# A change to a kernel

A Trainium2 kernel in Tile. Each change is traced through the code before it is run; then its result is given, and at the end why.

## The inputs

From the reference program:

~~~python
kernel_name = 'mk_conv_attn_hybrid_d4_conv_nhwc128_9c205d'
~~~

The reference program's inputs, by name, type and shape:

~~~text
x: float32 [8, 56, 56, 128]
L0_conv_w_in: float32 [128, 128]
L0_conv_b_in: float32 [128]
L0_conv_dw_w: float32 [128, 1, 3, 3]
L0_conv_dw_b: float32 [128]
L0_conv_bn_g: float32 [128]
L0_conv_bn_b: float32 [128]
L0_conv_bn_m: float32 [128]
L0_conv_bn_v: float32 [128]
L0_conv_w_off: float32 [128, 72]
L0_conv_b_off: float32 [72]
L0_conv_w_msk: float32 [128, 36]
L0_conv_b_msk: float32 [36]
L0_conv_w_out: float32 [128, 128]
L0_conv_b_out: float32 [128]
L0_conv_ln1_g: float32 [128]
L0_conv_ln1_b: float32 [128]
L0_conv_w_fc1: float32 [128, 512]
L0_conv_b_fc1: float32 [512]
L0_conv_w_fc2: float32 [512, 128]
L0_conv_b_fc2: float32 [128]
L0_conv_ln2_g: float32 [128]
L0_conv_ln2_b: float32 [128]
L0_conv_gamma1: float32 [128]
L0_conv_gamma2: float32 [128]
L2_attn_W_k: float32 [128, 128]
L2_attn_W_q: float32 [128, 128]
L2_attn_W_v: float32 [128, 128]
L2_attn_W_o: float32 [128, 128]
L2_ffn_gate_w: float32 [64, 128]
L2_ffn_gate_b: float32 [64]
L2_ffn_weight1: float32 [64, 129, 512]
L2_ffn_weight2: float32 [64, 513, 128]
L3_attn_w_in: float32 [384, 128]
L3_attn_w_out: float32 [128, 128]
L3_attn_b_out: float32 [128]
L3_attn_ln_w: float32 [128]
L3_ffn_gate_w: float32 [64, 128]
L3_ffn_gate_b: float32 [64]
L3_ffn_weight1: float32 [64, 129, 512]
L3_ffn_weight2: float32 [64, 513, 128]
~~~

## The kernel

This version passes the check below. Parts that the changes do not touch are left out, as marked.

~~~python
from contextlib import ExitStack
import concourse.bass as bass
import concourse.tile as tile
from concourse import mybir
from concourse._compat import with_exitstack
from concourse.masks import make_identity
F32 = mybir.dt.float32
I32 = mybir.dt.int32
AF = mybir.ActivationFunctionType
ALU = mybir.AluOpType
AX = mybir.AxisListType
PSUM = bass.MemoryType.PSUM
DRAM = bass.MemoryType.DRAM
NB, IH, IW, C = 8, 56, 56, 128
S = IH * IW
T = 112
NT = S // T
GT = 4
NG = NT // GT
QC = GT * T
KT = -(-S // 128)
PW = IW + 2
GRP, NP, CG = 4, 9, 32
GP = GRP * NP
# ... lines 25 to 28 left out
PH, PX, NX = 7, 4, 14
SW = PX + 4
KP = (PH + 4) * SW
R4 = 4 * C
WB, WCOLS, WSTEP, WITER, WEPS = 64, NB * S * C // 64, 9, 5, 0.01
WHALF = WCOLS // 2
HD, DK = 8, 16
H3, D3 = 4, 32
# ... lines 37 to 42 stand in the diff
    nc = tc.nc
    k = Consts()
    k.ident = pool.tile([128, 128], F32, name="ident")
    make_identity(nc, k.ident)
    k.eps = pool.tile([128, 1], F32, name="eps_col")
    nc.vector.memset(k.eps, EPS)
    k.mhalf = pool.tile([128, 32], F32, name="mhalf")
# ... lines 50 to 55 stand in the diff
    nc.sync.dma_start(t, ap.partition_broadcast(parts))
    return t
def col(nc, pool, ap, name):
    n = ap.shape[0] // 128
    t = pool.tile([128, n], F32, name=name)
    with nc.allow_non_contiguous_dma(reason="a small vector over the partitions"):
        nc.sync.dma_start(t, ap.rearrange("(n p) -> p n", p=128))
    return t
def norm_stats(nc, k, pool, x, n, tag):
    st = pool.tile([T, n, 6], F32, tag=tag + "st", name=tag + "st")
    mv = pool.tile([T, n, 2], F32, tag=tag + "mv", name=tag + "mv")
    rs = pool.tile([T, n], F32, tag=tag + "rs", name=tag + "rs")
    for i in range(n):
        nc.vector.bn_stats(st[:, i], x[:, i])
        nc.vector.bn_aggr(mv[:, i], st[:, i])
    nc.scalar.activation(rs, mv[:, :, 1], AF.Sqrt, bias=k.eps[:T])
    nc.vector.reciprocal(rs, rs)
    return mv, rs
def normalize(nc, out, x, mv, rs, i):
# ... lines 75 to 82 left out
def conv_layer(tc, k, x, w, z):
    nc = tc.nc
    n_batch = x.shape[0]
    with ExitStack() as ctx:
        cp = ctx.enter_context(tc.tile_pool(name="l0c", bufs=1))
        dp = ctx.enter_context(tc.tile_pool(name="l0d", bufs=1, space=DRAM))
# ... lines 89 to 94 left out
        q.w_in = cp.tile([C, C], F32, name="w_in")
# ... lines 96 to 98 left out
        q.w_out = cp.tile([C, C], F32, name="w_out")
        nc.sync.dma_start(q.w_out, w["w_out"])
        q.w1 = cp.tile([C, R4], F32, name="w1")
        nc.sync.dma_start(q.w1, w["w_fc1"])
        q.w2 = cp.tile([C, 4, C], F32, name="w2")
        nc.sync.dma_start(q.w2, w["w_fc2"].rearrange("(f p) c -> p f c", p=128))
        q.b1 = col(nc, cp, w["b_fc1"], "b1")
        q.b_out = col(nc, cp, w["b_out"], "b_out")
        q.b2 = col(nc, cp, w["b_fc2"], "b2")
# ... lines 108 to 118 left out
        with ExitStack() as pre:
            ip = pre.enter_context(tc.tile_pool(name="l0i", bufs=1))
# ... lines 121 to 200 left out
                acc = hp.tile([C, IH, IW], F32, name="acc")
# ... lines 202 to 209 left out
                hT = hp.tile([C, PH, PX, T // NX, NX], F32, name="hT")
# ... lines 211 to 268 left out
def advance(gens, n=1):
    for g in list(gens[:n]):
        try:
            next(g)
        except StopIteration:
            gens.remove(g)
def sample_near(tc, k, q, n_batch):
    nc = tc.nc
    with ExitStack() as ctx:
        bp = ctx.enter_context(tc.tile_pool(name="snb", bufs=1))
        op = ctx.enter_context(tc.tile_pool(name="sno", bufs=1))
        xp = ctx.enter_context(tc.tile_pool(name="snx", bufs=3))
        hp = ctx.enter_context(tc.tile_pool(name="snh", bufs=1))
        rp = ctx.enter_context(tc.tile_pool(name="snr", bufs=2))
        wp = ctx.enter_context(tc.tile_pool(name="snw", bufs=2))
        ps = ctx.enter_context(tc.tile_pool(name="sns", bufs=4, space=PSUM))
        pst = ctx.enter_context(tc.tile_pool(name="snt", bufs=2, space=PSUM))
        psp = ctx.enter_context(tc.tile_pool(name="snp", bufs=2, space=PSUM))
        WS = KP * GRP + SW * GRP - (PX - 1) * GRP
# ... lines 288 to 323 left out
                    pr = rp.tile([T, 2 * PX, 3, 3 * GRP], F32, name="pr")[:, : n_r * PX]
# ... lines 325 to 379 left out
        def drain(gens):
            while gens:
                advance(gens, len(gens))
        flight = []
# ... lines 384 to 404 left out
        drain(flight)
def token_norm(nc, k, wp, x, out):
    st = wp.tile([T, GT, 6], F32, name="st")
    mv = wp.tile([T, GT, 2], F32, name="mv")
    rs = wp.tile([T, GT], F32, name="rs")
    ms = wp.tile([T, GT], F32, name="ms")
# ... lines 411 to 458 left out
    nc.scalar.activation(mT, p, AF.Identity, bias=q.b2)
# ... lines 460 to 470 left out
        bp = ctx.enter_context(tc.tile_pool(name="sab", bufs=1))
        wp = ctx.enter_context(tc.tile_pool(name="saw", bufs=1))
        ps = ctx.enter_context(tc.tile_pool(name="sap", bufs=6, space=PSUM))
        idx = bp.tile([T, NT, GP], I32, name="idx")
        wt = bp.tile([T, NT, GP, 4], F32, name="wt4")
        with tc.tile_pool(name="sac", bufs=1) as tp:
            corner_table(tc, k, q, x, n, tp, ps)
        with tc.tile_pool(name="saa", bufs=1) as tp:
# ... lines 479 to 578 left out
    part = bp.tile([T, 1], I32, name="part")
    nc.gpsimd.iota(part, pattern=[[0, 1]], base=0, channel_multiplier=1)
    pf = bp.tile([T, 1], F32, name="pf")
    nc.vector.tensor_copy(pf, part)
    py = bp.tile([T, 1], F32, name="py")
# ... lines 584 to 612 left out
    at = bp.tile([T, 2, NT, GP], F32, name="at")
# ... lines 614 to 637 left out
    row = bp.tile([T, NT, GP], F32, name="row")
# ... lines 639 to 656 left out
    first = (0, -WHALF % WSTEP)
# ... lines 658 to 662 left out
        bp = ctx.enter_context(tc.tile_pool(name="l1b", bufs=1))
        wp = ctx.enter_context(tc.tile_pool(name="l1w", bufs=3))
        sp = ctx.enter_context(tc.tile_pool(name="l1s", bufs=2))
        ps = ctx.enter_context(tc.tile_pool(name="l1p", bufs=3, space=PSUM))
        ps1 = ctx.enter_context(tc.tile_pool(name="l1p1", bufs=1, space=PSUM))
        ps2 = ctx.enter_context(tc.tile_pool(name="l1p2", bufs=2, space=PSUM))
# ... lines 669 to 677 left out
        tot = bp.tile([2 * WB, 1], F32, name="tot")
# ... lines 679 to 717 left out
        mean = bp.tile([2 * WB, 1], F32, name="mean")
# ... lines 719 to 723 left out
        sq = bp.tile([WB, WB], F32, name="sq")
# ... lines 725 to 727 left out
        ones = bp.tile([WB, WB], F32, name="ones")
        nc.vector.memset(ones, 1.0)
        p = ps.tile([WB, 1], F32, tag="m", name="p_norm")
        nc.tensor.matmul(p, ones, ssum, start=True, stop=True)
# ... lines 732 to 758 left out
        both = bp.tile([2 * WB, 2 * WB], F32, name="both")
# ... lines 760 to 783 left out
def load_tokens(nc, dst, src):
    nc.sync.dma_start(dst, src.rearrange("(t p) c -> p t c", p=T))
def norm_and_transpose(nc, k, pool, ps, tag, x, xn, xT):
    mv, rs = norm_stats(nc, k, pool, x, NT, "nt")
# ... lines 788 to 803 left out
    n_b = yv.shape[1]
    with ExitStack() as ctx:
        cp = ctx.enter_context(tc.tile_pool(name="akc", bufs=1))
        bp = ctx.enter_context(tc.tile_pool(name="akb", bufs=2))
        ps = ctx.enter_context(tc.tile_pool(name="akp", bufs=6, space=PSUM))
# ... lines 809 to 821 left out
            mv = bp.tile([T, NT, 2], F32, name="mv")
            st = bp.tile([T, NT, 6], F32, name="st")
# ... lines 824 to 827 left out
            xT = bp.tile([C, S], F32, name="xT")
            for g in range(NG):
                xn = bp.tile([T, GT, C], F32, name="xn")
# ... lines 831 to 868 left out
            sq = bp.tile([128, 2 * KT * 4, DK], F32, name="sq", bufs=1)
            v = va.rearrange("p g t j d -> p (g t j) d")[:, :, :DK]
            nc.gpsimd.tensor_tensor(sq, v, v, ALU.mult)
            top = bp.tile([128, 2 * KT * 4], F32, name="top")
# ... lines 873 to 878 left out
        one = cp.tile([1, 1], F32, name="top_1")
        nc.vector.tensor_reduce(one, p, AX.X, ALU.max)
        p = ps.tile([128, 1], F32, tag="m", name="p_low")
        nc.tensor.matmul(p, k.ones, one, start=True, stop=True)
# ... lines 883 to 887 left out
    rs = pool.tile([T, n], F32, name="rs")
# ... lines 889 to 893 left out
    n_b = yv.shape[1]
    with ExitStack() as ctx:
        kp = ctx.enter_context(tc.tile_pool(name="atk", bufs=2))
        bp = ctx.enter_context(tc.tile_pool(name="atb", bufs=1))
        wp = ctx.enter_context(tc.tile_pool(name="atw", bufs=2))
        ep = ctx.enter_context(tc.tile_pool(name="ate", bufs=5))
# ... lines 900 to 902 left out
        parts = [(n, g) for n in range(n_b) for g in range(2)]
# ... lines 904 to 906 left out
        xn = bp.tile([T, NT, C], F32, name="xn")
        pr = bp.tile([E, S], F32, name="pr")
        sel = bp.tile([E, S], F32, name="sel")
        pooled = bp.tile([C, E], F32, name="pooled")
# ... lines 911 to 961 left out
            st = wp.tile([T, GT, 6], F32, name="st")
            mv = wp.tile([T, GT, 2], F32, name="mv")
# ... lines 964 to 971 left out
            xT = wp.tile([C, QC], F32, name="xT")
# ... lines 973 to 982 left out
        def choose(n):
            select_tokens(nc, wp, pr, sel)
            nc.sync.dma_start(sel_out[n], sel)
            yield
            yield
            yield
            for c in range(NG):
                p = psm.tile([T, GT, E], F32, tag="m", name="p_sel")
                for i in range(GT):
                    t = c * GT + i
                    nc.tensor.transpose(
                        p[:, i], sel[:, t * T : (t + 1) * T], k.ident[:E, :E]
                    )
                sT = wp.tile([T, GT, E], F32, name="sT")
                nc.vector.tensor_copy(sT, p)
                yield
                p = psm.tile([C, E], F32, tag="m", name="p_pool")
                for i in range(GT):
                    nc.tensor.matmul(
                        p, xn[:, c * GT + i], sT[:, i], start=(i == 0), stop=(i == GT - 1)
                    )
                if c == 0:
                    nc.vector.tensor_copy(pooled, p)
                else:
                    nc.vector.tensor_tensor(pooled, pooled, p, ALU.add)
                yield
            nc.sync.dma_start(pool_out[n], pooled)
# ... lines 1010 to 1045 left out
    n_b = yv.shape[1]
    with tc.For_i(0, n_b) as n:
        with tc.tile_pool(name="tok1", bufs=1) as tp:
# ... lines 1049 to 1091 left out
        bp = ctx.enter_context(tc.tile_pool(name="anb", bufs=1))
        wp = ctx.enter_context(tc.tile_pool(name="anw", bufs=3))
# ... lines 1094 to 1100 left out
        qT = bp.tile([128, S], F32, name="qT")
        nc.vector.tensor_scalar(qT, kT, w.one16, None, ALU.subtract)
        part = bp.tile([T, NT, 4, 4], F32, name="part")
        top = bp.tile([T, NT, 4, 32], F32, name="top")
# ... lines 1105 to 1169 left out
    top = wp.tile([E, 1], F32, name="top")
    nc.vector.tensor_reduce(top, pr, AX.X, ALU.max, negate=True)
    tot = wp.tile([E, 1], F32, name="tot")
    nc.scalar.activation(pr, pr, AF.Exp, bias=top, accum_out=tot)
    nc.vector.reciprocal(tot, tot)
    nc.vector.tensor_scalar(pr, pr, tot, None, ALU.mult)
    best = wp.tile([E, 8], F32, name="best")
    nc.vector.max(best, pr)
    nc.vector.match_replace(out=sel, in_to_replace=best, in_values=pr, imm_value=-1.0)
    nc.vector.scalar_tensor_tensor(sel, sel, 0.0, pr, ALU.is_lt, ALU.mult)
def route(tc, k, t_sb, gate_w, gate_b, pool_out, sel_out):
    nc = tc.nc
    with ExitStack() as ctx:
        bp = ctx.enter_context(tc.tile_pool(name="rtb", bufs=1))
        wp = ctx.enter_context(tc.tile_pool(name="rtw", bufs=2))
        ps = ctx.enter_context(tc.tile_pool(name="rtp", bufs=4, space=PSUM))
        ps1 = ctx.enter_context(tc.tile_pool(name="rtp1", bufs=1, space=PSUM))
        xn = bp.tile([T, NT, C], F32, name="xn")
        xT = bp.tile([C, S], F32, name="xT")
        norm_and_transpose(nc, k, wp, ps, "m", t_sb, xn, xT)
        pr = bp.tile([E, S], F32, name="pr")
        for c in range(NG):
            cols = slice(c * QC, (c + 1) * QC)
            p = ps.tile([E, QC], F32, tag="m", name="p_g")
            nc.tensor.matmul(p, gate_w, xT[:, cols], start=True, stop=True)
            nc.vector.tensor_scalar(pr[:, cols], p, gate_b, None, ALU.add)
        sel = bp.tile([E, S], F32, name="sel")
        select_tokens(nc, wp, pr, sel)
        nc.sync.dma_start(sel_out, sel)
        acc = ps1.tile([C, E], F32, name="acc")
        for g in range(NG):
            p = ps.tile([T, GT, E], F32, tag="m", name="p_sel")
            for i in range(GT):
                t = g * GT + i
                nc.tensor.transpose(
                    p[:, i], sel[:, t * T : (t + 1) * T], k.ident[:E, :E]
                )
            sT = wp.tile([T, GT, E], F32, name="sT")
            nc.scalar.copy(sT, p)
            for i in range(GT):
                t = g * GT + i
                nc.tensor.matmul(
                    acc, xn[:, t], sT[:, i], start=(t == 0), stop=(t == NT - 1)
                )
# ... lines 1214 to 1268 stand in the diff
        bp = ctx.enter_context(tc.tile_pool(name="spb", bufs=1))
        ps = ctx.enter_context(tc.tile_pool(name="spp", bufs=3, space=PSUM))
        sel = bp.tile([E, S], F32, name="sel")
        nc.sync.dma_start(sel, sel_in)
        oe = bp.tile([E, C], F32, name="oe")
        nc.scalar.dma_start(oe, out_in)
        for g in range(NG):
            p = ps.tile([T, GT, C], F32, tag="m", name="p_s")
            for i in range(GT):
                t = g * GT + i
                nc.tensor.matmul(
                    p[:, i], sel[:, t * T : (t + 1) * T], oe, start=True, stop=True
                )
            tiles = slice(g * GT, (g + 1) * GT)
            nc.vector.tensor_tensor(t_sb[:, tiles], t_sb[:, tiles], p, ALU.add)
def linear_context(tc, k, w, t_sb, xT_out, ctx_out, max_out):
    nc = tc.nc
    with ExitStack() as ctx:
        bp = ctx.enter_context(tc.tile_pool(name="lcb", bufs=1))
        wp = ctx.enter_context(tc.tile_pool(name="lcw", bufs=3))
        ps = ctx.enter_context(tc.tile_pool(name="lcp", bufs=4, space=PSUM))
        ps1 = ctx.enter_context(tc.tile_pool(name="lcp1", bufs=1, space=PSUM))
        xn = bp.tile([T, NT, C], F32, name="xn")
        xT = bp.tile([C, S], F32, name="xT")
        norm_and_transpose(nc, k, wp, ps, "m", t_sb, xn, xT)
        nc.sync.dma_start(xT_out, xT)
        part = bp.tile([C, NG], F32, name="part")
# ... lines 1296 to 1324 left out
def context_weights(tc, k, w, pool, ctx_in, max_in):
    nc = tc.nc
    n_b = ctx_in.shape[0]
    cw = pool.tile([C, C], F32, name="cw")
    with ExitStack() as ctx:
        bp = ctx.enter_context(tc.tile_pool(name="cwb", bufs=1))
        ps = ctx.enter_context(tc.tile_pool(name="cwp", bufs=1, space=PSUM))
        parts = bp.tile([C, n_b, C + 1], F32, name="parts")
        nc.sync.dma_start(parts, ctx_in.rearrange("n c e -> c n e"))
        tops = bp.tile([C, n_b], F32, name="tops")
        with nc.allow_non_contiguous_dma(reason="a few maxima of each channel"):
            nc.sync.dma_start(tops, max_in.rearrange("n c o -> c (n o)"))
        top = bp.tile([C, 1], F32, name="top")
        nc.vector.tensor_reduce(top, tops, AX.X, ALU.max, negate=True)
        nc.scalar.activation(tops, tops, AF.Exp, bias=top)
        tot = bp.tile([C, C + 1], F32, name="tot")
        nc.vector.memset(tot, 0.0)
        for b in range(n_b):
            nc.vector.scalar_tensor_tensor(
                tot, parts[:, b], tops[:, b : b + 1], tot, ALU.mult, ALU.add
            )
        den = bp.tile([C, 1], F32, name="den")
        nc.vector.reciprocal(den, tot[:, C : C + 1])
        blk = bp.tile([C, C], F32, name="blk")
        nc.vector.memset(blk, 0.0)
        for h in range(H3):
            r = slice(h * D3, (h + 1) * D3)
            nc.vector.tensor_scalar(
                blk[r, r], tot[r, r], den[r], 1.0 / (n_b * S), ALU.mult, ALU.mult
            )
        p = ps.tile([C, C], F32, name="p_blk")
        nc.tensor.transpose(p, blk, k.ident)
        blkT = bp.tile([C, C], F32, name="blkT")
        nc.vector.tensor_copy(blkT, p)
        p = ps.tile([C, C], F32, name="p_cw")
        nc.tensor.matmul(p, blkT, w.w_out, start=True, stop=True)
        nc.vector.tensor_copy(cw, p)
    return cw
def linear_attention(tc, k, w, cw, t_sb, xT_in):
    nc = tc.nc
    G = GT * H3
    with ExitStack() as ctx:
# ... lines 1367 to 1372 left out
        for g in range(NG):
# ... lines 1374 to 1391 left out
            qT = wp.tile([C, QC], F32, name="qT")
            transpose_group(nc, k, ps, "m", qT, q, nc.scalar.copy)
            p = ps.tile([T, GT, C], F32, tag="m", name="p_y")
            for i in range(GT):
                nc.tensor.matmul(
                    p[:, i], qT[:, i * T : (i + 1) * T], cw, start=True, stop=True
                )
            nc.vector.tensor_tensor(
                y[:, g * GT : (g + 1) * GT],
                p,
                w.b_out.unsqueeze(1).to_broadcast([T, GT, C]),
                ALU.add,
            )
        mv, rs = norm_stats(nc, k, bp, y, NT, "la")
        for t in range(NT):
            normalize(nc, y[:, t], y[:, t], mv, rs, t)
        nc.vector.tensor_tensor(
# ... lines 1409 to 1414 stand in the diff
    raw = pool.tile([128, m, 128], F32, name=name + "_raw")
    nc.sync.dma_start(raw, ap.rearrange("(m p) c -> p m c", p=128))
    for i in range(m):
        p = ps.tile([128, 128], F32, tag="tr", name="p_tr")
        nc.tensor.transpose(p, raw[:, i], k.ident)
        nc.vector.tensor_copy(t[:, i * 128 : (i + 1) * 128], p)
    return t
def gate_weights(nc, k, pool, ps, gate_w, gate_b, name):
    raw = pool.tile([E, C], F32, name=name + "_raw")
    nc.sync.dma_start(raw, gate_w)
    p = ps.tile([C, E], F32, tag="tr", name="p_tr")
# ... lines 1426 to 1434 stand in the diff
    n_b = out.shape[0]
    with ExitStack() as ctx:
        cp = ctx.enter_context(tc.tile_pool(name="tlc", bufs=1))
        dp = ctx.enter_context(tc.tile_pool(name="tld", bufs=1, space=DRAM))
        t_a = dp.tile([n_b, S, C], F32, name="t_a")
        t_b = dp.tile([n_b, S, C], F32, name="t_b")
        t_c = dp.tile([n_b, S, C], F32, name="t_c")
        kT_d = dp.tile([n_b, 2, 128, S], F32, name="kT_d")
        va_d = dp.tile([n_b, 2, 128, KT * 128], F32, name="va_d")
        xT_d = dp.tile([n_b, C, S], F32, name="xT_d")
        ctx_d = dp.tile([n_b, C, C + 1], F32, name="ctx_d")
        max_d = dp.tile([n_b, C, 1], F32, name="max_d")
        sel_d = [dp.tile([n_b, E, S], F32, name=f"sel_d{i}") for i in range(2)]
        pool_d = [dp.tile([n_b, C, E], F32, name=f"pool_d{i}") for i in range(2)]
        oe_d = [dp.tile([n_b, E, C], F32, name=f"oe_d{i}") for i in range(2)]
        w = Consts()
        with tc.tile_pool(name="tlp", bufs=2, space=PSUM) as ps:
            wkT = transposed(nc, k, cp, ps, a["L2_attn_W_k"], "wkT")
            w.wk = cp.tile([C, HD, 32], F32, name="wk")
# ... lines 1454 to 1456 left out
            )
            w.wv = wkT
            w.wo = transposed(nc, k, cp, ps, a["L2_attn_W_o"], "wo")
            w.w_in = transposed(nc, k, cp, ps, a["L3_attn_w_in"], "w_in")
            w.w_out = transposed(nc, k, cp, ps, a["L3_attn_w_out"], "w_out")
            gates = [
                gate_weights(
                    nc, k, cp, ps, a[f"L{i}_ffn_gate_w"], a[f"L{i}_ffn_gate_b"], f"gate{i}"
# ... lines 1465 to 1507 stand in the diff
    dp = ctx.enter_context(tc.tile_pool(name="between", bufs=1, space=DRAM))
    n_b = a["x"].shape[0]
    k = make_consts(tc, cp)
    z = dp.tile([IH, n_b, IW, C], F32, name="z")
    y = dp.tile([IH, n_b, IW, C], F32, name="y")
    w = {n.removeprefix("L0_conv_"): v for n, v in a.items() if n.startswith("L0_")}
    conv_layer(tc, k, a["x"], w, z)
    whiten_layer(tc, k, z, y)
    token_layers(tc, k, a, y, out.rearrange("n h w c -> n (h w) c"))
_L0 = [
    "w_in", "b_in", "dw_w", "dw_b", "bn_g", "bn_b", "bn_m", "bn_v", "w_off", "b_off",
    "w_msk", "b_msk", "w_out", "b_out", "ln1_g", "ln1_b", "w_fc1", "b_fc1", "w_fc2",
    "b_fc2", "ln2_g", "ln2_b", "gamma1", "gamma2",
]
_FFN = ["gate_w", "gate_b", "weight1", "weight2"]
# ... lines 1523 to 1530 left out
_OUT = ((NB, IH, IW, C), "float32")
# ... lines 1532 to 1551 left out
~~~

## The check

Each version is built for the chip and then run in the instruction-level simulator with its race detector on. The run must end, and the outputs must be finite and agree with the reference within bounds. A version can fail by a data race, a semaphore race, a deadlock, NaN or inf, wrong values, a read of memory that it has not written, or a refusal by the build. The simulator fills memory that was never written with NaN and refuses most reads of bytes that still belong to an earlier tile. Tile gives a tile its slot at its first write; tiles of one tag take their slots in the order in which the code first writes them, while other ready work may be reordered; a deadlock over slots is found when the kernel is built. The race detector takes semaphore waits and drains, with what follows from them, as order. Queue order serves between TensorE's matmuls and transposes, except in the row-tile case below; on another engine it does not order a compute instruction's write after an earlier compute instruction's read, whatever the distance. It also counts as data races, when nothing orders them, two engines on one PSUM bank and 32-partition quadrant, reads included; two matmuls from different row tiles of one tiling mode into one bank and quadrant; and two Pool instructions in which different Q7 cores both read or both write the same 16 partitions, the cores being counted from each operand's start partition. A wait on an engine's compute instruction covers its earlier compute instructions. Most reads of SBUF or PSUM bytes last written under another tensor's name are refused, padding included.

## Change 1, to the kernel above

~~~diff
--- before.py
+++ after.py
@@ -37,6 +37,8 @@
 E, HID, EG = 64, 512, 4
 EPS = 1e-5
 SMALL = 60.0
+BOUND = 40.0
+TG, NTT = 4, NB * S // 128
 class Consts:
     pass
 def make_consts(tc, pool):
@@ -50,6 +52,11 @@
     nc.vector.memset(k.mhalf, -0.5)
     k.ones = pool.tile([1, 128], F32, name="ones_row")
     nc.vector.memset(k.ones, 1.0)
+    k.ones_c = pool.tile([128, 1], F32, name="ones_col")
+    nc.vector.memset(k.ones_c, 1.0)
+    k.rows4 = pool.tile([EG, EG, 32], F32, name="rows4")
+    nc.vector.tensor_copy(k.rows4, k.ident[:EG, :EG].unsqueeze(2).to_broadcast([EG, EG, 32]))
+    k.rows4 = k.rows4.rearrange("p a b -> p (a b)")
     return k
 def row_bc(nc, pool, ap, parts, name):
     t = pool.tile([parts, ap.shape[-1]], F32, name=name)
@@ -1214,55 +1221,6 @@
         out = wp.tile([C, E], F32, name="pooled")
         nc.vector.tensor_copy(out, acc)
         nc.sync.dma_start(pool_out, out)
-def experts(tc, k, pooled, weight1, weight2, out):
-    nc = tc.nc
-    n_b = pooled.shape[0]
-    with ExitStack() as ctx:
-        cp = ctx.enter_context(tc.tile_pool(name="exc", bufs=1))
-        wp = ctx.enter_context(tc.tile_pool(name="exw", bufs=3))
-        ps = ctx.enter_context(tc.tile_pool(name="exp", bufs=2, space=PSUM))
-        x = cp.tile([C, n_b, E], F32, name="x")
-        nc.sync.dma_start(x, pooled.rearrange("n c e -> c n e"))
-        for e0 in range(0, E, EG):
-            es = slice(e0, e0 + EG)
-            w1 = wp.tile([C, EG, HID], F32, name="w1")
-            nc.sync.dma_start(w1, weight1[es, :C, :].rearrange("e d h -> d e h"))
-            b1 = wp.tile([1, EG, HID], F32, name="b1")
-            nc.scalar.dma_start(b1, weight1[es, C : C + 1, :].rearrange("e d h -> d e h"))
-            w2 = wp.tile([128, EG, 4, C], F32, name="w2")
-            for i in range(EG):
-                nc.sync.dma_start(
-                    w2[:, i],
-                    weight2[e0 + i, :HID, :].rearrange("(f p) o -> p f o", p=128),
-                )
-            b2 = wp.tile([1, EG, C], F32, name="b2")
-            nc.scalar.dma_start(
-                b2, weight2[es, HID : HID + 1, :].rearrange("e d o -> d e o")
-            )
-            p = ps.tile([128, EG, 4, n_b], F32, tag="h", name="p_h")
-            for i in range(EG):
-                for f in range(4):
-                    cols = slice(f * 128, (f + 1) * 128)
-                    nc.tensor.matmul(
-                        p[:, i, f], w1[:, i, cols], x[:, :, e0 + i], start=True, stop=False
-                    )
-                    nc.tensor.matmul(
-                        p[:, i, f], b1[:, i, cols], k.ones[:, :n_b], start=False, stop=True
-                    )
-            h = wp.tile([128, EG, 4, n_b], F32, name="h")
-            nc.scalar.activation(h, p, AF.Gelu)
-            p = ps.tile([n_b, EG, C], F32, tag="o", name="p_o")
-            for i in range(EG):
-                for f in range(4):
-                    nc.tensor.matmul(
-                        p[:, i], h[:, i, f], w2[:, i, f], start=(f == 0), stop=False
-                    )
-                nc.tensor.matmul(
-                    p[:, i], k.ones[:, :n_b], b2[:, i], start=False, stop=True
-                )
-            o = wp.tile([n_b, EG, C], F32, name="o")
-            nc.vector.tensor_copy(o, p)
-            nc.sync.dma_start(out[:, es, :], o)
 def spread(tc, t_sb, sel_in, out_in):
     nc = tc.nc
     with ExitStack() as ctx:
@@ -1409,6 +1367,425 @@
             y, y, w.ln_w.unsqueeze(1).to_broadcast([T, NT, C]), ALU.mult
         )
         nc.vector.tensor_tensor(t_sb, t_sb, y, ALU.add)
+def pieces(lo, n):
+    out = []
+    while n:
+        b, at = divmod(lo, S)
+        m = min(n, S - at)
+        out.append((b, at, m))
+        lo, n = lo + m, n - m
+    return out
+def staggered(gens):
+    flight = []
+    for g in gens:
+        flight.append(g)
+        advance(flight, len(flight))
+    while flight:
+        advance(flight, len(flight))
+def flat_tiles(ap):
+    return ap.rearrange("n s c -> (n s) c").rearrange("(i p) c -> p i c", p=128)
+def expert_layer(tc, k, wp, x, weight1, weight2, out, between=None):
+    nc = tc.nc
+    n_b = out.shape[0]
+    with ExitStack() as ctx:
+        cp = ctx.enter_context(tc.tile_pool(name="elc", bufs=1))
+        hp = ctx.enter_context(tc.tile_pool(name="elh", bufs=2))
+        ps = ctx.enter_context(tc.tile_pool(name="elp", bufs=2, space=PSUM))
+        o_all = cp.tile([128, E // EG, C], F32, name="o_all")
+        def group(g):
+            e0 = g * EG
+            es = slice(e0, e0 + EG)
+            w1 = wp.tile([C, EG, HID], F32, name="w1")
+            nc.sync.dma_start(w1, weight1[es, :C, :].rearrange("e d h -> d e h"))
+            b1 = hp.tile([EG, HID], F32, name="b1")
+            nc.scalar.dma_start(b1, weight1[es, C, :])
+            w2 = wp.tile([128, EG, 4, C], F32, name="w2")
+            for i in range(EG):
+                nc.sync.dma_start(
+                    w2[:, i],
+                    weight2[e0 + i, :HID, :].rearrange("(f p) o -> p f o", p=128),
+                )
+            b2 = hp.tile([EG, C], F32, name="b2")
+            nc.scalar.dma_start(b2, weight2[es, HID, :])
+            if between is not None:
+                between(g)
+            yield
+            p = ps.tile([128, HID], F32, tag="h", name="p_h")
+            for i in range(EG):
+                r = slice(32 * i, 32 * i + 32)
+                nc.tensor.matmul(p[r], x[:, e0 + i], w1[:, i], start=True, stop=False)
+            for i in range(EG):
+                r = slice(32 * i, 32 * i + 32)
+                nc.tensor.matmul(p[r], k.rows4[:, r], b1, start=False, stop=True)
+            h = hp.tile([128, HID], F32, name="h")
+            nc.scalar.activation(h, p, AF.Gelu)
+            yield
+            p = ps.tile([128, 4, 128], F32, tag="t", name="p_ht")
+            for f in range(4):
+                nc.tensor.transpose(p[:, f], h[:, f * 128 : (f + 1) * 128], k.ident)
+            hT = hp.tile([128, 4, 128], F32, name="hT")
+            nc.vector.tensor_copy(hT, p)
+            yield
+            p = ps.tile([128, C], F32, tag="o", name="p_o")
+            for f in range(4):
+                for i in range(EG):
+                    r = slice(32 * i, 32 * i + 32)
+                    nc.tensor.matmul(
+                        p[r], hT[:, f, r], w2[:, i, f], start=(f == 0), stop=False
+                    )
+            for i in range(EG):
+                r = slice(32 * i, 32 * i + 32)
+                nc.tensor.matmul(p[r], k.rows4[:, r], b2, start=False, stop=True)
+            nc.vector.tensor_copy(o_all[:, g], p)
+        staggered(group(g) for g in range(E // EG))
+        ov = out.rearrange("n (g i) c -> i n g c", i=EG)
+        for i in range(EG):
+            nc.scalar.dma_start(ov[i], o_all[32 * i : 32 * i + n_b])
+def load_experts(nc, pool, oe_in):
+    oe = pool.tile([2 * E, NB // 2, C], F32, name="oe")
+    for h in range(2):
+        nc.scalar.dma_start(
+            oe[E * h : E * h + E],
+            oe_in.rearrange("(m h) e c -> h e m c", h=2)[h],
+        )
+    return oe
+def spread_group(nc, pool, p, g, sel_in, oe):
+    at = 0
+    sel = pool.tile([2 * E, TG * 128], F32, name="sel")
+    runs = pieces(g * TG * 128, TG * 128)
+    if len(runs) > 1:
+        nc.gpsimd.memset(sel, 0.0)
+    for b, a, m in runs:
+        rows = slice(E * (b % 2), E * (b % 2) + E)
+        nc.sync.dma_start(sel[rows, at : at + m], sel_in[b, :, a : a + m])
+        at += m
+    yield
+    for i in range(TG):
+        b = (g * TG + i) * 128 // S
+        rows = slice(E * (b % 2), E * (b % 2) + E) if len(runs) == 1 else slice(0, 2 * E)
+        nc.tensor.matmul(
+            p[:, i],
+            sel[rows, i * 128 : (i + 1) * 128],
+            oe[rows, b // 2],
+            start=True,
+            stop=True,
+        )
+def group_stats(nc, k, wp, t, tag):
+    st = wp.tile([128, TG, 6], F32, tag=tag + "st", name=tag + "st")
+    mv = wp.tile([128, TG, 2], F32, tag=tag + "mv", name=tag + "mv")
+    rs = wp.tile([128, TG], F32, tag=tag + "rs", name=tag + "rs")
+    ms = wp.tile([128, TG], F32, tag=tag + "ms", name=tag + "ms")
+    for i in range(TG):
+        nc.vector.bn_stats(st[:, i], t[:, i])
+        nc.vector.bn_aggr(mv[:, i], st[:, i])
+    nc.vector.tensor_scalar(rs, mv[:, :, 1], EPS, None, ALU.add)
+    nc.gpsimd.tensor_tensor(rs, rs, k.mhalf[:, :TG], ALU.pow)
+    nc.vector.scalar_tensor_tensor(ms, mv[:, :, 0], -1.0, rs, ALU.mult, ALU.mult)
+    return rs, ms
+def bounded_sums(tc, k, w, t, sel_in, oe_in, qT_out, total):
+    nc = tc.nc
+    with ExitStack() as ctx:
+        bp = ctx.enter_context(tc.tile_pool(name="bsb", bufs=1))
+        sp = ctx.enter_context(tc.tile_pool(name="bss", bufs=3))
+        wp = ctx.enter_context(tc.tile_pool(name="bsw", bufs=3))
+        ps = ctx.enter_context(tc.tile_pool(name="bsp", bufs=3, space=PSUM))
+        ps2 = ctx.enter_context(tc.tile_pool(name="bsq", bufs=2, space=PSUM))
+        ps1 = ctx.enter_context(tc.tile_pool(name="bsa", bufs=1, space=PSUM))
+        xns = []
+        for i in range(4):
+            xn = bp.tile([128, TG, 132], F32, name=f"xn{i}")
+            nc.gpsimd.memset(xn[:, :, C : C + 1], 1.0)
+            xns.append(xn)
+        acc = ps1.tile([C, C + 1], F32, name="acc")
+        oe = load_experts(nc, bp, oe_in)
+        def group(g):
+            tg = t[:, g * TG : (g + 1) * TG]
+            p = ps.tile([128, TG, C], F32, tag="a", name="p_s")
+            yield from spread_group(nc, sp, p, g, sel_in, oe)
+            nc.vector.tensor_tensor(tg, tg, p, ALU.add)
+            rs, ms = group_stats(nc, k, wp, tg, "b")
+            yield
+            xn = xns[g % 4]
+            for i in range(TG):
+                nc.gpsimd.tensor_scalar(
+                    xn[:, i, :C],
+                    tg[:, i],
+                    rs[:, i : i + 1],
+                    ms[:, i : i + 1],
+                    ALU.mult,
+                    ALU.add,
+                )
+            yield
+            p = ps.tile([C, TG, 128], F32, tag="a", name="p_xt")
+            for i in range(TG):
+                nc.tensor.transpose(p[:, i], xn[:, i, :C], k.ident)
+            xT = wp.tile([C, TG, 128], F32, name="xT")
+            nc.scalar.copy(xT, p)
+            yield
+            p = ps2.tile([128, TG, 2 * C], F32, tag="qk", name="p_qk")
+            for i in range(TG):
+                nc.tensor.matmul(
+                    p[:, i], xT[:, i], w.w_in[:, : 2 * C], start=True, stop=True
+                )
+            e = wp.tile([128, TG, 2 * C], F32, name="e")
+            nc.scalar.activation(e, p, AF.Exp, bias=w.bound)
+            yield
+            for i in range(TG):
+                nc.tensor.matmul(
+                    acc,
+                    e[:, i, C:],
+                    xn[:, i, : C + 1],
+                    start=(g == 0 and i == 0),
+                    stop=(g == NTT // TG - 1 and i == TG - 1),
+                )
+            r = wp.tile([128, TG * H3], F32, name="r")
+            q = wp.tile([128, TG, C], F32, name="q", bufs=2)
+            nc.vector.tensor_reduce(
+                r.rearrange("p (a h) -> p a h", h=H3),
+                e[:, :, :C].rearrange("p a (h d) -> p a h d", d=D3),
+                AX.X,
+                ALU.add,
+            )
+            nc.vector.reciprocal(r, r)
+            nc.vector.tensor_tensor(
+                q.rearrange("p a (h d) -> p a h d", d=D3),
+                e[:, :, :C].rearrange("p a (h d) -> p a h d", d=D3),
+                r.rearrange("p (a h) -> p a h", h=H3)
+                .unsqueeze(3)
+                .to_broadcast([128, TG, H3, D3]),
+                ALU.mult,
+            )
+            yield
+            p = ps.tile([C, TG, 128], F32, tag="a", name="p_qt")
+            for i in range(TG):
+                nc.tensor.transpose(p[:, i], q[:, i], k.ident)
+            qT = wp.tile([C, TG * 128], F32, name="qT", bufs=2)
+            nc.scalar.copy(qT, p.rearrange("c a b -> c (a b)"))
+            nc.sync.dma_start(qT_out[:, g * TG * 128 : (g + 1) * TG * 128], qT)
+        staggered(group(g) for g in range(NTT // TG))
+        nc.vector.tensor_copy(total, acc)
+def output_weights(tc, k, w, total, cw2):
+    nc = tc.nc
+    with ExitStack() as ctx:
+        bp = ctx.enter_context(tc.tile_pool(name="owb", bufs=1))
+        ps = ctx.enter_context(tc.tile_pool(name="owp", bufs=1, space=PSUM))
+        p = ps.tile([C, C], F32, name="p_ut")
+        nc.tensor.transpose(p, total[:, :C], k.ident)
+        uT = bp.tile([C, C], F32, name="uT")
+        nc.vector.tensor_copy(uT, p)
+        den = bp.tile([C, 1], F32, name="den")
+        nc.vector.reciprocal(den, total[:, C : C + 1])
+        p = ps.tile([C, C], F32, name="p_uv")
+        nc.tensor.matmul(p, uT, w.w_in[:, 2 * C :], start=True, stop=True)
+        blk = bp.tile([C, C], F32, name="blk")
+        nc.vector.memset(blk, 0.0)
+        for h in range(H3):
+            r = slice(h * D3, (h + 1) * D3)
+            nc.vector.tensor_scalar(
+                blk[r, r], p[r, r], den[r], D3**-0.5 / (NTT * 128), ALU.mult, ALU.mult
+            )
+        p = ps.tile([C, C], F32, name="p_bt")
+        nc.tensor.transpose(p, blk, k.ident)
+        blkT = bp.tile([C, C], F32, name="blkT")
+        nc.vector.tensor_copy(blkT, p)
+        p = ps.tile([C, C], F32, name="p_cw")
+        nc.tensor.matmul(p, blkT, w.w_out, start=True, stop=True)
+        cw = cw2[:, :C]
+        nc.vector.scalar_tensor_tensor(cw, w.b_out2, 1.0 / H3, p, ALU.mult, ALU.add)
+        mean = bp.tile([C, 1], F32, name="mean")
+        nc.vector.tensor_reduce(mean, cw, AX.X, ALU.add)
+        nc.vector.tensor_scalar(mean, mean, -1.0 / C, None, ALU.mult)
+        nc.vector.tensor_scalar(cw, cw, mean, None, ALU.add)
+        nc.vector.tensor_tensor(cw2[:, C:], cw, w.ln_w2, ALU.mult)
+def outputs_and_routes(tc, k, w, cw2, gate, t, qT_in, t_out, sel_out, x, scale):
+    nc = tc.nc
+    gate_w, gate_b = gate
+    HT = 2 * S // 128
+    with ExitStack() as ctx:
+        bp = ctx.enter_context(tc.tile_pool(name="orb", bufs=1))
+        sp = ctx.enter_context(tc.tile_pool(name="ors", bufs=1))
+        pp = ctx.enter_context(tc.tile_pool(name="orr", bufs=2))
+        wp = ctx.enter_context(tc.tile_pool(name="orw", bufs=3))
+        ps = ctx.enter_context(tc.tile_pool(name="orp", bufs=4, space=PSUM))
+        ps2 = ctx.enter_context(tc.tile_pool(name="orq", bufs=2, space=PSUM))
+        first = bp.tile([128, 1], F32, name="first")
+        nc.gpsimd.memset(first[:E], 0.0)
+        nc.gpsimd.memset(first[E:], float(S))
+        prs = {}
+        late = []
+        def group(g):
+            cols = slice(g * TG * 128, (g + 1) * TG * 128)
+            qT = wp.tile([C, TG, 128], F32, name="qT", bufs=4)
+            nc.sync.dma_start(qT, qT_in[:, cols].rearrange("c (a b) -> c a b", a=TG))
+            yield
+            p = ps2.tile([128, TG, 2 * C], F32, tag="y", name="p_y")
+            for i in range(TG):
+                nc.tensor.matmul(p[:, i], qT[:, i], cw2, start=True, stop=True)
+            sq = wp.tile([128, C], F32, name="sq")
+            rs = wp.tile([128, TG], F32, name="rs")
+            for i in range(TG):
+                nc.scalar.activation(
+                    sq, p[:, i, :C], AF.Square, accum_out=rs[:, i : i + 1]
+                )
+            nc.vector.tensor_scalar(rs, rs, 1.0 / C, EPS, ALU.mult, ALU.add)
+            nc.gpsimd.tensor_tensor(rs, rs, k.mhalf[:, :TG], ALU.pow)
+            tg = t[:, g * TG : (g + 1) * TG]
+            yield
+            for i in range(TG):
+                nc.vector.scalar_tensor_tensor(
+                    tg[:, i], p[:, i, C:], rs[:, i : i + 1], tg[:, i], ALU.mult, ALU.add
+                )
+            lo = g * TG
+            while lo < (g + 1) * TG:
+                m, at = divmod(lo, HT)
+                n = min((g + 1) * TG - lo, HT - at)
+                tv = t_out[m].rearrange("(i p) c -> p i c", p=128)
+                nc.sync.dma_start(tv[:, at : at + n], t[:, lo : lo + n])
+                lo += n
+            rs, ms = group_stats(nc, k, wp, tg, "o")
+            yield
+            xn = wp.tile([128, TG, C], F32, name="xn")
+            for i in range(TG):
+                nc.gpsimd.tensor_scalar(
+                    xn[:, i],
+                    tg[:, i],
+                    rs[:, i : i + 1],
+                    ms[:, i : i + 1],
+                    ALU.mult,
+                    ALU.add,
+                )
+            yield
+            p = ps.tile([C, TG, 128], F32, tag="a", name="p_xt")
+            for i in range(TG):
+                nc.tensor.transpose(p[:, i], xn[:, i], k.ident)
+            xT = wp.tile([C, TG * 128], F32, name="xT")
+            nc.scalar.copy(xT, p.rearrange("c a b -> c (a b)"))
+            yield
+            p = ps.tile([128, TG * 128], F32, tag="a", name="p_g")
+            at = 0
+            for b, a, m in pieces(g * TG * 128, TG * 128):
+                if b // 2 not in prs:
+                    prs[b // 2] = pp.tile([128, S], F32, name="pr")
+                r = slice(E * (b % 2), E * (b % 2) + E)
+                nc.tensor.matmul(
+                    p[r, at : at + m], gate_w, xT[:, at : at + m], start=True, stop=True
+                )
+                nc.scalar.activation(
+                    prs[b // 2][r, a : a + m],
+                    p[r, at : at + m],
+                    AF.Identity,
+                    bias=gate_b[r],
+                )
+                at += m
+                if b % 2 and a + m == S:
+                    late.append(choose(b // 2))
+        def choose(m):
+            pr = prs.pop(m)
+            best = wp.tile([128, 8], F32, name="best")
+            nc.vector.max(best, pr)
+            yield
+            idx = wp.tile([128, 8], mybir.dt.uint32, name="idx")
+            nc.vector.max_index(idx, best, pr)
+            ntop = wp.tile([128, 1], F32, name="ntop")
+            nc.vector.tensor_scalar(ntop, best[:, :1], -1.0, None, ALU.mult)
+            ex = sp.tile([128, S], F32, name="ex")
+            tot = wp.tile([128, 1], F32, name="tot")
+            nc.scalar.activation(ex, pr, AF.Exp, bias=ntop, accum_out=tot)
+            vals = wp.tile([128, 8], F32, name="vals")
+            nc.scalar.activation(vals, best, AF.Exp, bias=ntop)
+            yield
+            at = wp.tile([128, 8], F32, name="at")
+            nc.vector.tensor_copy(at, idx)
+            nc.vector.tensor_scalar(at, at, first, None, ALU.add)
+            row = wp.tile([128, 8], I32, name="row")
+            nc.vector.tensor_copy(row, at)
+            got = sp.tile([128, 8, C], F32, name="got")
+            for j in range(8):
+                nc.gpsimd.indirect_dma_start(
+                    out=got[:, j],
+                    out_offset=None,
+                    in_=t_out[m],
+                    in_offset=bass.IndirectOffsetOnAxis(ap=row[:, j : j + 1], axis=0),
+                )
+            yield
+            nc.vector.match_replace(
+                out=pr, in_to_replace=best, in_values=pr, imm_value=-3e38
+            )
+            yield
+            nc.vector.scalar_tensor_tensor(ex, pr, -1e38, ex, ALU.is_lt, ALU.mult)
+            for h in range(2):
+                nc.sync.dma_start(sel_out[2 * m + h], ex[E * h : E * h + E])
+            nc.vector.reciprocal(scale[:, m : m + 1], tot)
+            nc.vector.tensor_scalar(vals, vals, scale[:, m : m + 1], None, ALU.mult)
+            yield
+            st = wp.tile([128, 8, 6], F32, name="cst")
+            mv = wp.tile([128, 8, 2], F32, name="cmv")
+            for j in range(8):
+                nc.vector.bn_stats(st[:, j], got[:, j])
+                nc.vector.bn_aggr(mv[:, j], st[:, j])
+            rs = wp.tile([128, 8], F32, name="crs")
+            nc.vector.tensor_scalar(rs, mv[:, :, 1], EPS, None, ALU.add)
+            nc.gpsimd.tensor_tensor(rs, rs, k.mhalf[:, :8], ALU.pow)
+            yield
+            nc.vector.tensor_tensor(rs, rs, vals, ALU.mult)
+            pool = wp.tile([128, C], F32, name="pool")
+            for j in range(8):
+                nc.vector.tensor_scalar(
+                    got[:, j], got[:, j], mv[:, j, :1], rs[:, j : j + 1],
+                    ALU.subtract, ALU.mult,
+                )
+            nc.vector.tensor_reduce(
+                pool, got.rearrange("p j c -> p c j"), AX.X, ALU.add
+            )
+            yield
+            p = ps.tile([C, 2, E], F32, tag="a", name="p_pool")
+            nc.tensor.transpose(p.rearrange("c h e -> c (h e)"), pool, k.ident)
+            nc.vector.tensor_copy(
+                x[:, :, 2 * m : 2 * m + 2], p.rearrange("c h e -> c e h")
+            )
+        flight = []
+        for g in range(NTT // TG):
+            flight.append(group(g))
+            advance(flight, len(flight))
+            advance(late, len(late))
+        while flight or late:
+            advance(flight, len(flight))
+            advance(late, len(late))
+def last_spread(tc, k, t, sel_in, oe_in, scale, out):
+    nc = tc.nc
+    ov = flat_tiles(out)
+    with ExitStack() as ctx:
+        sp = ctx.enter_context(tc.tile_pool(name="lss", bufs=3))
+        ps = ctx.enter_context(tc.tile_pool(name="lsp", bufs=6, space=PSUM))
+        bp = ctx.enter_context(tc.tile_pool(name="lsb", bufs=1))
+        oe = load_experts(nc, bp, oe_in)
+        for m in range(NB // 2):
+            nc.vector.tensor_scalar(
+                oe[:, m], oe[:, m], scale[:, m : m + 1], None, ALU.mult
+            )
+        def group(g):
+            tg = t[:, g * TG : (g + 1) * TG]
+            p = ps.tile([128, TG, C], F32, tag="a", name="p_s")
+            yield from spread_group(nc, sp, p, g, sel_in, oe)
+            nc.vector.tensor_tensor(tg, tg, p, ALU.add)
+            nc.scalar.dma_start(ov[:, g * TG : (g + 1) * TG], tg)
+        staggered(group(g) for g in range(NTT // TG))
+def key_bound(tc, k, w, pool, small):
+    nc = tc.nc
+    with tc.tile_pool(name="kbp", bufs=1, space=PSUM) as ps:
+        sq = pool.tile([C, 2 * C], F32, name="kb_sq")
+        nc.vector.tensor_tensor(sq, w.w_in[:, : 2 * C], w.w_in[:, : 2 * C], ALU.mult)
+        p = ps.tile([1, 2 * C], F32, name="p_kb")
+        nc.tensor.matmul(p, k.ones_c, sq, start=True, stop=True)
+        top = pool.tile([1, 2], F32, name="kb_top")
+        nc.vector.tensor_reduce(top[:, :1], p, AX.X, ALU.max)
+        nc.vector.tensor_scalar(top[:, :1], top[:, :1], C * 1.01, 1e-30, ALU.mult, ALU.add)
+        nc.gpsimd.tensor_tensor(top[:, 1:], top[:, :1], k.mhalf[:1, :1], ALU.pow)
+        nc.vector.tensor_tensor(top[:, :1], top[:, :1], top[:, 1:], ALU.mult)
+        nc.vector.tensor_scalar(small, top[:, :1], BOUND, None, ALU.is_le)
+        p = ps.tile([128, 1], F32, name="p_kc")
+        nc.tensor.matmul(p, k.ones, top[:, :1], start=True, stop=True)
+        nc.vector.tensor_scalar(w.bound, p, -1.0, None, ALU.mult)
 def transposed(nc, k, pool, ps, ap, name):
     m = ap.shape[0] // 128
     t = pool.tile([128, m * 128], F32, name=name)
@@ -1426,9 +1803,10 @@
     nc.tensor.transpose(p, raw, k.ident[:E, :E])
     t = pool.tile([C, E], F32, name=name)
     nc.vector.tensor_copy(t, p)
-    b = pool.tile([E, 1], F32, name=name + "_b")
+    b = pool.tile([2 * E, 1], F32, name=name + "_b")
     with nc.allow_non_contiguous_dma(reason="one bias on each partition"):
-        nc.sync.dma_start(b, gate_b.unsqueeze(1))
+        nc.sync.dma_start(b[:E], gate_b.unsqueeze(1))
+        nc.sync.dma_start(b[E:], gate_b.unsqueeze(1))
     return t, b
 def token_layers(tc, k, a, y, out):
     nc = tc.nc
@@ -1465,43 +1843,87 @@
                 )
                 for i in (2, 3)
             ]
-        w.b_out = row_bc(nc, cp, a["L3_attn_b_out"], T, "b_out")
-        w.ln_w = row_bc(nc, cp, a["L3_attn_ln_w"], T, "ln_w")
+        w.b_out2 = row_bc(nc, cp, a["L3_attn_b_out"], 128, "b_out")
+        w.ln_w2 = row_bc(nc, cp, a["L3_attn_ln_w"], 128, "ln_w")
+        w.b_out, w.ln_w = w.b_out2[:T], w.ln_w2[:T]
+        w.bound = cp.tile([128, 1], F32, name="bound")
+        fits = cp.tile([1, 1], I32, name="fits")
+        key_bound(tc, k, w, cp, fits)
         w.one16 = cp.tile([128, 1], F32, name="one16")
         nc.vector.tensor_reduce(w.one16, k.ident[:, DK::32], AX.X, ALU.add)
         yv = y.rearrange("(t a) n w c -> a n w t c", a=2)
         low = cp.tile([128, 1], F32, name="low")
         small = cp.tile([1, 1], I32, name="small")
         attention_keys(tc, k, w, yv, kT_d, va_d, low, small)
-        dest = (t_a, *gates[0], pool_d[0], sel_d[0])
+        dest = (t_a, gates[0][0], gates[0][1][:E], pool_d[0], sel_d[0])
         taken = nc.values_load(small[0:1, 0:1], min_val=0, max_val=1)
         with tc.If(taken > 0) as both:
             attend(tc, k, w, low, yv, kT_d, va_d, *dest)
         with both.Else():
             attend_any(tc, k, w, yv, kT_d, va_d, *dest)
-        experts(tc, k, pool_d[0], a["L2_ffn_weight1"], a["L2_ffn_weight2"], oe_d[0])
-        with tc.For_i(0, n_b) as n:
-            with tc.tile_pool(name="tok2", bufs=1) as tp:
-                t = tp.tile([T, NT, C], F32, name="t")
-                load_tokens(nc, t, t_a[n])
-                spread(tc, t, sel_d[0][n], oe_d[0][n])
-                nc.sync.dma_start(t_b[n].rearrange("(t p) c -> p t c", p=T), t)
-                linear_context(tc, k, w, t, xT_d[n], ctx_d[n], max_d[n])
-        cw = context_weights(tc, k, w, cp, ctx_d, max_d)
-        with tc.For_i(0, n_b) as n:
-            with tc.tile_pool(name="tok3", bufs=1) as tp:
-                t = tp.tile([T, NT, C], F32, name="t")
-                load_tokens(nc, t, t_b[n])
-                linear_attention(tc, k, w, cw, t, xT_d[n])
-                nc.sync.dma_start(t_c[n].rearrange("(t p) c -> p t c", p=T), t)
-                route(tc, k, t, *gates[1], pool_d[1][n], sel_d[1][n])
-        experts(tc, k, pool_d[1], a["L3_ffn_weight1"], a["L3_ffn_weight2"], oe_d[1])
-        with tc.For_i(0, n_b) as n:
-            with tc.tile_pool(name="tok4", bufs=1) as tp:
-                t = tp.tile([T, NT, C], F32, name="t")
-                load_tokens(nc, t, t_c[n])
-                spread(tc, t, sel_d[1][n], oe_d[1][n])
-                nc.sync.dma_start(out[n].rearrange("(t p) c -> p t c", p=T), t)
+        qT_d = dp.tile([C, n_b * S], F32, name="qT_d")
+        t_p = [dp.tile([2 * S, C], F32, name=f"t_p{i}") for i in range(n_b // 2)]
+        tp = ctx.enter_context(tc.tile_pool(name="tlt", bufs=1))
+        t = tp.tile([128, NTT, C], F32, name="t_all")
+        x = tp.tile([C, E, 32], F32, name="x")
+        nc.gpsimd.memset(x, 0.0)
+        scale = tp.tile([128, n_b // 2], F32, name="scale")
+        xr = tp.tile([C, n_b, E], F32, name="xr")
+        nc.sync.dma_start(xr, pool_d[0].rearrange("n c e -> c n e"))
+        nc.vector.tensor_copy(x[:, :, :n_b], xr.rearrange("c n e -> c e n"))
+        tin = flat_tiles(t_a)
+        def some_tokens(g):
+            if g % 2 == 0 and g < 14:
+                part = slice(14 * g, 14 * g + 28)
+                nc.sync.dma_start(t[:, part], tin[:, part])
+        with tc.tile_pool(name="tle", bufs=3) as ep:
+            expert_layer(
+                tc,
+                k,
+                ep,
+                x,
+                a["L2_ffn_weight1"],
+                a["L2_ffn_weight2"],
+                oe_d[0],
+                some_tokens,
+            )
+        bounded = nc.values_load(fits[0:1, 0:1], min_val=0, max_val=1)
+        with tc.If(bounded > 0) as both:
+            with tc.tile_pool(name="tlu", bufs=1) as up:
+                total = up.tile([C, C + 1], F32, name="total")
+                bounded_sums(tc, k, w, t, sel_d[0], oe_d[0], qT_d, total)
+                cw2 = up.tile([C, 2 * C], F32, name="cw2")
+                output_weights(tc, k, w, total, cw2)
+                outputs_and_routes(
+                    tc, k, w, cw2, gates[1], t, qT_d, t_p, sel_d[1], x, scale
+                )
+        with both.Else():
+            with tc.For_i(0, n_b) as n:
+                with tc.tile_pool(name="tok2", bufs=1) as up:
+                    tn = up.tile([T, NT, C], F32, name="t")
+                    load_tokens(nc, tn, t_a[n])
+                    spread(tc, tn, sel_d[0][n], oe_d[0][n])
+                    nc.sync.dma_start(t_b[n].rearrange("(t p) c -> p t c", p=T), tn)
+                    linear_context(tc, k, w, tn, xT_d[n], ctx_d[n], max_d[n])
+            with tc.tile_pool(name="tok5", bufs=1) as up:
+                cw = context_weights(tc, k, w, up, ctx_d, max_d)
+                with tc.For_i(0, n_b) as n:
+                    with tc.tile_pool(name="tok3", bufs=1) as vp:
+                        tn = vp.tile([T, NT, C], F32, name="t")
+                        load_tokens(nc, tn, t_b[n])
+                        linear_attention(tc, k, w, cw, tn, xT_d[n])
+                        nc.sync.dma_start(t_c[n].rearrange("(t p) c -> p t c", p=T), tn)
+                        gw, gb = gates[1]
+                        route(tc, k, tn, gw, gb[:E], pool_d[1][n], sel_d[1][n])
+            nc.sync.dma_start(t, flat_tiles(t_c))
+            nc.sync.dma_start(xr, pool_d[1].rearrange("n c e -> c n e"))
+            nc.vector.tensor_copy(x[:, :, :n_b], xr.rearrange("c n e -> c e n"))
+            nc.vector.memset(scale, 1.0)
+        with tc.tile_pool(name="tlf", bufs=3) as ep:
+            expert_layer(
+                tc, k, ep, x, a["L3_ffn_weight1"], a["L3_ffn_weight2"], oe_d[1]
+            )
+        last_spread(tc, k, t, sel_d[1], oe_d[1], scale, out)
 @with_exitstack
 def conv_attn_hybrid_kernel(ctx, tc, a, out):
     cp = ctx.enter_context(tc.tile_pool(name="const", bufs=1))
~~~

### Trace

1. Hunks in order.
- Constants `BOUND = 40.0`, `TG = 4`, `NTT = 8*3136//128 = 196`.
- `make_consts`: new `k.ones_c` [128,1] and `k.rows4` [4,128], built from `k.ident`.
- `experts` removed, with pools exc, exw, exp.
- Added `pieces`, `staggered`, `flat_tiles`, `expert_layer` (PSUM tags h, t, o), `load_experts`, `spread_group`, `group_stats`, `bounded_sums`, `output_weights`, `outputs_and_routes`, `last_spread`, `key_bound`.
- `gate_weights`: bias tile becomes [128,1], two DMAs.
- `token_layers`: `w.bound`, `fits`, pool tlt (`t_all`, `x`, `scale`, `xr`), DRAM `qT_d` and `t_p`, a second `tc.If`.

2. `key_bound` runs first. `p` is [1,256] fp32, 1 KiB, one bank. `top[:, :1]` is written by the reduce and `top[:, 1:]` by the pow before the product, which gives x·x^-0.5. The second matmul has K=1 and M=128. `w.bound` and `fits` are both written. The Trainium skill does not say whether Pool supports `ALU.pow`, and the passing code's use of `k.mhalf` lies in lines left out.

3. SBUF in `expert_layer`, bytes per partition.
- tlt: `t_all` 196·512 = 100352, `x` 8192, `xr` 2048, `scale` 16. Total about 110.6 KB.
- tle: (`w1` 8192 + `w2` 8192)·3 = 49152.
- `o_all` 8192; elh (2048+512+2048+2048)·2 = 13312.
- The sum is 181264 against about 212992, which leaves 31 KB for constants, `tlc` included: about 11 KB in the printed lines.

4. Its PSUM use is 3 tags × 2 bufs = 6 banks. Do the four `p[r]` groups with `start=True` clear each other's bits? Each `r` is its own 32-partition quadrant, and the Trainium skill, "PSUM — Partial Sum Buffer", states that groups in different quadrants of one bank are independent. The bias matmul `k.rows4[:, r]` has K=4 from partition 0, so it shares the row position of the others. Columns 8..31 of `x` are zero from `nc.gpsimd.memset(x, 0.0)`, so all 128 rows of `h` are finite.

5. Slots there. A generator has four segments, and `advance` walks the oldest first. In round r, group r-3 reads `w2` and `b2`, then group r writes them. `w2` has 3 slots: group r takes the slot of r-3, whose reader is earlier in the code. `b2` has 2 slots: group r needs the slot of r-2, whose last read is `nc.tensor.matmul(p[r], k.rows4[:, r], b2, ...)` in round r+1. That read depends on `hT` of r-2 and not on anything of group r. The later first write in tag h (group r-1) needs only `b1` of r-1. The scheduler can hold the `b2` DMA back, so no cycle forms.

6. `some_tokens`: g = 0, 2, …, 12 loads 0:28, 28:56, …, 168:196, which covers all 196 tiles.

7. `spread_group`. Batch boundaries fall at 3136·b, that is tile 24.5·b.
- g=0: one run, `rows` 0:64, `oe[0:64, 0]`.
- g=6, tokens 3072..3583: runs (0,3072,64) and (1,0,448). `sel` is zeroed, all 128 rows are used, and `b//2 = 0` for tiles 24..27.
- g=12, boundary 6272 = start of tile 49: tile 48 gives b=1 and `oe[:, 0]`, tiles 49..51 give b=2 and `oe[:, 1]`. The unused half is zero.
- Even boundaries are whole tiles, so a tile never straddles two pairs. g=48 has b=7 and rows 64:128.
Within one `p` all four matmuls use the same `rows`, so one row tile writes each bank.

8. PSUM in `bounded_sums`: tag a 3 banks, tag qk [128,4,256] = 4 KiB × 2 = 4 banks, `acc` 516 bytes in 1 bank. The total is 8 of 8. Each `p[:, i]` of qk is 1 KiB inside a bank. Every tag-a tile is written and read within one segment, so 3 slots rotate.

9. `xns[g % 4]`. With segments numbered 0..6, group g writes `xn` in segment 2 (round g+2) and last reads it in segment 5 (round g+5). Group g+4 writes in round g+6, after that read. Column C comes from the memset, and columns 129..131 are never read. The Pool operands all start at partition 0.

10. Arithmetic. `w.bound` is minus an upper limit of |q| and |k| (norm of `xn` at most √C), so the exponents lie in [-80, 0] when `fits` holds. `blk[r, r]` takes `p[r, r]` from PSUM with `den[r]` on the same partitions. Folding `b_out/H3` into every row needs each row of `q` to sum to H3 = 4, and it does: four heads, each normalised to 1. `D3**-0.5` stands in `blk`, and the old q scaling is left out of the printed lines. If the reference scales q after its softmax, the fold still holds, since only the `blk` part carries the factor.

11. SBUF in `outputs_and_routes`.
- tlt 110608, tlu 1540, ors 12544 + 4096, orr 25088.
- orw: `qT` 8192, `xn` 6144, `xT` 6144, `sq` 1536, `pool` 1536, small tiles about 2500.
- The sum is about 180 KB, which fits. `bounded_sums` comes to about 162 KB.
PSUM is 4 + 2×2 = 8 banks.

12. The gate segment. At g=6, `p[0:64, 0:64]` and `p[64:128, 64:512]` lie in different quadrants. At g=12, `p[64:128, 0:128]` completes pair 0 and `prs[1]` opens in the second slot. `prs[2]` opens at g=24, twelve rounds later, while `choose` takes eight. Each activation reads exactly what its matmul wrote.

13. `choose(m)`. `t_out[m]` is fully written in segment 2 of the same or earlier groups: at g=12, tile 48 goes to `t_p[0]` and tiles 49..51 to `t_p[1]`. Indices are `idx` + 0 or 3136, below 6272. The gather names the whole tile, and Tile orders it after those stores. The two `first` memsets only write, on partitions 0..63 and 64..127. Do two cores write the same 16 partitions? Counted from each start partition, core 0 writes 0..15 in one and 64..79 in the other, so no 16 partitions are shared.

14. `ex` is unnormalised and kept only where `pr < -1e38`. `scale[:, m]` has rows h·64+e, the layout of `oe[:, m]`, and `last_spread` applies it. `vals·scale` gives the pooled weights, and `x[:, :, 2m:2m+2]` receives [c, e, h]. The p_y tile is read by ScalarE and then by VectorE, and the VectorE read depends on `rs`, which follows all four activations. The repeated `sq` writes are dependencies that Tile tracks.

15. Both branches write `scale`, `x` and `sel_d[1]` before `last_spread`, which stores tiles 0..195. The removed loops held no manual waits.

16. Forecast. No certain fault was found. The riskiest new access is the two-slot `b2` held across three rounds, closed by its reader not depending on later groups. Next are the full 8-bank budgets and the indirect gather from `t_out[m]`. Residual risk lies in a builder refusal or a race in this large amount of new code. A pass is expected.

Verdict before the run: it passes the check (chance of passing: 62 in 100).

### Result

The version passed the check. It also gave the right result on a Trainium2 chip.

## Why change 1 passed

A near version failed with a data race:

~~~text
PsumBankConflict: PSUM bank conflict (core 0): PE WRITE(p_s_75447) and the earlier PE WRITE(p_s_75447) both use PSUM bank 2, partitions 0-31, and nothing orders them: the earlier instruction is PE instruction #32162 and engine PE is only synchronized with PE instructions through #32149. PSUM collision: two Tensor Engine matmuls from different row tiles (stationary operands at SBUF partitions 64 and 0, tiling mode 64x128) write the same PSUM bank quadrant (partitions 0-127 and 0-127) without ordering. The PE array runs different row tiles of one tiling mode concurrently; on trn2 this is NRT error 1004 (PSUM_COLLISION) at 4 or more fp32 columns per matmul and silently wrong sums at 1-2 columns [cut]
~~~

From that version to this one (the hunks that bear on the fault; 6 others are left out):

~~~diff
--- before.py
+++ after.py
@@ -1453,18 +1453,19 @@
     at = 0
     sel = pool.tile([2 * E, TG * 128], F32, name="sel")
-    parts = []
-    for b, a, m in pieces(g * TG * 128, TG * 128):
+    runs = pieces(g * TG * 128, TG * 128)
+    if len(runs) > 1:
+        nc.gpsimd.memset(sel, 0.0)
+    for b, a, m in runs:
         rows = slice(E * (b % 2), E * (b % 2) + E)
         nc.sync.dma_start(sel[rows, at : at + m], sel_in[b, :, a : a + m])
-        while m:
-            n = min(m, 128 - at % 128)
-            parts.append((at, n, rows, b // 2))
-            at, m = at + n, m - n
+        at += m
     yield
-    for at, n, rows, m in parts:
+    for i in range(TG):
+        b = (g * TG + i) * 128 // S
+        rows = slice(E * (b % 2), E * (b % 2) + E) if len(runs) == 1 else slice(0, 2 * E)
         nc.tensor.matmul(
-            p[at % 128 : at % 128 + n, at // 128],
-            sel[rows, at : at + n],
-            oe[rows, m],
+            p[:, i],
+            sel[rows, i * 128 : (i + 1) * 128],
+            oe[rows, b // 2],
             start=True,
             stop=True,
~~~

The weak place is `spread_group`. Its `p` is [128, 4, 128] fp32, 2048 bytes, one bank for four matmuls. The Trainium skill, "PSUM — Partial Sum Buffer", states that different row tiles may not write one bank at once, and that software must order them. The message agrees: error 1004 at 4 or more columns, and these matmuls write 128.

The near version used `sel[rows, at : at + n]` with `rows` chosen per batch. A group crossing a batch boundary therefore mixed stationary operands at partitions 0 and 64. The message shows both writes covering partitions 0-127. The first group to fit is g=12, likely the one reported: tile 48 (b=1, rows 64:128), then tile 49 (b=2, rows 0:64).

The passing version closes this with `... if len(runs) == 1 else slice(0, 2 * E)`. The seven crossing groups (6, 12, 18, 24, 30, 36, 42) contract over all 128 rows, and every other group uses one half throughout, so each `p` sees one row tile. `nc.gpsimd.memset(sel, 0.0)` supplies zeros for the other batch's rows. Even boundaries fall on whole tiles (6272 = 49·128), so `oe[rows, b // 2]` is the right pair. The chip run gave the right result.

The trace in hindsight. Step 7 decided it: "all four matmuls use the same `rows`". Step 16 ranked `b2` riskiest and omitted this place.

Step 5 is false in "The later first write in tag h (group r-1) needs only `b1`": that write precedes group r's `b2` DMA in round r, and reads `x` and `w1`. No cycle follows.

Step 11 is false in "about 162 KB": its own method gives about 156 KB. Step 3 is low in "about 11 KB": the printed constant tiles, `kb_sq` and the `make_consts` tiles included, come to about 12.5 KB, which still fits.

Steps 2 and 10 rested on left-out lines (`k.mhalf` use, old q scaling). The result settles `ALU.pow` on Pool, the eight-bank budgets and the `b2` slots; the printed result does not say which `tc.If` branch ran, so whether the gather ran stays open.

To carry over. When several matmuls write one PSUM tile and their stationary operand is a partition slice chosen by index, such as `rows` from `b % 2`, run the boundary trips by hand. Check that all writes of one tiling mode into one bank and quadrant come from the same row tile, or that a wait or an explicit drain orders them.
